# A change to a kernel

A Trainium2 kernel in raw Bass. Each change is traced through the code before it is run; then its result is given, and at the end why.

## The inputs

From the reference program:

~~~python
kernel_name = 'mk_decoder_postln_d1_seqx_r4_331bc4'
~~~

The reference program's inputs, by name, type and shape:

~~~text
x: float32 [16, 112, 1024]
ctx_4096: float32 [16, 375, 1024]
L0_attn_Wqkv: float32 [1024, 768]
L0_attn_bqkv: float32 [768]
L0_attn_Wo: float32 [256, 1024]
L0_attn_bo: float32 [1024]
L0_xattn_Wq: float32 [1024, 1024]
L0_xattn_bq: float32 [1024]
L0_xattn_Wk: float32 [1024, 1024]
L0_xattn_bk: float32 [1024]
L0_ffn_gate_qweight: int32 [128, 2752]
L0_ffn_gate_scales: float32 [8, 2752]
L0_ffn_gate_qzeros: int32 [8, 344]
L0_ffn_gate_g_idx: int32 [1024]
L0_ffn_up_qweight: int32 [128, 2752]
L0_ffn_up_scales: float32 [8, 2752]
L0_ffn_up_qzeros: int32 [8, 344]
L0_ffn_up_g_idx: int32 [1024]
L0_ffn_down_qweight: int32 [344, 1024]
L0_ffn_down_scales: float32 [21, 1024]
L0_ffn_down_qzeros: int32 [21, 128]
L0_ffn_down_g_idx: int32 [2752]
~~~

## The kernel

This version passes the check below. Parts that the changes do not touch are left out, as marked.

~~~python
from contextlib import ExitStack
import numpy as np
import concourse.bass as bass
from concourse import mybir
F32 = mybir.dt.float32
F16 = mybir.dt.float16
BF16 = mybir.dt.bfloat16
I32 = mybir.dt.int32
U32 = mybir.dt.uint32
ALU = mybir.AluOpType
ACT = mybir.ActivationFunctionType
AX = mybir.AxisListType
RMAX = bass.bass_isa.ReduceOp.max
P = 128
EPS = 1e-5
PASSES = ((0, 0), (0, 1), (1, 0))
def decoder_layer(nc, t_in, out):
    x_d, ctx_d = t_in["x"], t_in["ctx_4096"]
    NB, S, D = x_d.shape
    CTX = ctx_d.shape[1]
# ... lines 21 to 24 left out
    KC = D // P
    HC = HD // P
    GB = 4
    NG = NB // GB
    TG = GB * S
    NT = NB * S
    NI = -(-FF // P)
    FP = NI * P
# ... lines 33 to 35 left out
    CP = [min(P, CTX - c * P) for c in range(-(-CTX // P))]
    CC = len(CP)
    XS = 1024.0
# ... lines 39 to 43 left out
    assert NG == 4 and NB % GB == 0 and TG <= 512 and D == 2 * HALF and NI % 2 == 0 and TT % 2 == 0 and KC == 8 and LASTC == P // 2
    assert 4 * GU == 32 and 3 * GD <= 64 and GD <= 32 and FF // 8 * GU == 64 * QZ and GU * FF % P == 0 and FF % 64 == 0
    x1_d = nc.dram_tensor("x1_scratch", (NT, D), F32).ap()
    x2_d = nc.dram_tensor("x2_scratch", (NT, D), F32).ap()
    x1p_d = nc.dram_tensor("x1_parts_scratch", (NT, 2 * D), F16).ap()
    wd_d = nc.dram_tensor("down_weights_scratch", (NI - 2, P, 2 * D), F16).ap()
    h_d = nc.dram_tensor("h_scratch", (TT, P, NI, 2, P), F16).ap()
# ... lines 51 to 54 left out
    with ExitStack() as ctx:
# ... lines 56 to 60 left out
        arena = sb("arena", [P, ARENA // 4], F32)
        def carve(byte, shape, dt):
            size = {F32: 4, I32: 4, U32: 4, F16: 2, BF16: 2}[dt]
            n = int(np.prod(shape)) * size
            assert byte % 4 == 0 and n % 4 == 0 and byte + n <= ARENA, (byte, n)
            v = arena[:, byte // 4:(byte + n) // 4]
            if dt is not F32:
                v = v.bitcast(dt)
            if len(shape) == 2:
                v = v.rearrange("p (a b) -> p a b", b=shape[1])
            elif len(shape) == 3:
                v = v.rearrange("p (a b c) -> p a b c", b=shape[1], c=shape[2])
            elif len(shape) == 4:
                v = v.rearrange("p (a b c d) -> p a b c d", b=shape[1], c=shape[2], d=shape[3])
            return v
        at_x2t = 0
        at_tab = at_x2t + KC * NT * 4
        at_rest = at_tab + 4 * 2 * D + 2 * FP + 2 * 2 * D
        at_xs = at_rest
        at_xt = at_xs + 2 * D * 4
        at_yo = at_xt + KC * TG * 4
        at_gt = at_yo + 2 * D * 4
        at_m = at_gt + KC * TG * 4
        at_ctx = at_m + KC * D * 4
        at_ctxt = at_ctx + 3 * CC * D * 4
        CTXP = CC * P
        at_pt3 = at_ctxt + KC * CTXP * 4
        at_ub = at_pt3 + CC * S * 4
        x2t = carve(at_x2t, [2, KC, NT], F16)
        wk = carve(at_x2t, [KC, D], F32)
        wkp = carve(at_x2t + 8 * D, [KC, 2, D], F16)
        unread = carve(at_x2t + KC * D * 4, [2, D], F32)
        wq = [carve(at_xs + i * KC * P * 4, [KC, P], F32) for i in range(2)]
        wqx = [carve(at_xt + i * KC * P * 4, [2, KC, P], F16) for i in range(2)]
        sel = [carve(at_tab + m * 4 * P, [2, P], BF16) for m in range(2)]
        tabc = [carve(at_tab + 8 * P + s * 8 * P, [2, 2 * P], BF16) for s in range(2)]
        selc = carve(at_tab + 24 * P, [P], BF16)
        tab_d = carve(at_tab + 28 * P, [D], BF16)
        xr3 = carve(at_tab + 28 * P + 2 * D, [2, D], F32)
        g_f = carve(at_tab + 28 * P + 10 * D, [2 * S], F32)
        x1p = carve(at_tab + 28 * P + 2 * D, [2, 2, D], F16)
        assert at_tab + 28 * P + 10 * D + 8 * S <= at_rest
        yo = carve(at_yo, [2, D], F32)
        xtp = carve(at_xt, [2, KC, TG], F16)
        gtp = carve(at_gt, [2, KC, TG], F16)
        acc_u = carve(at_xt + 2 * KC * P * 4, [D], F32)
        assert at_xt + 2 * KC * P * 4 + 4 * D <= at_yo
        part = carve(at_ctxt + 8 * D, [D], F32)
        assert 12 * D <= KC * CTXP * 4
# ... lines 110 to 113 left out
        otp = carve(at_gt + (2 * HC + 2) * TG * 4, [2, HC, TG], F16)
        m32 = carve(at_m - 8 * D, [KC, D], F32)
        mp = carve(at_m, [KC, 2, D], F16)
        wqkv = carve(at_m - 2 * 3 * HD * 4, [KC, 3 * HD], F32)
        wqp = carve(at_m, [KC, 2, 3 * HD], F16)
        wo = carve(at_xs, [HC, D], F32)
        wop = carve(at_m + KC * 3 * HD * 4, [HC, 2, D], F16)
        xs = carve(at_ctx, [GB, D], F32)
        v_sb = carve(at_ctx + GB * D * 4, [GB, HD], F32)
# ... lines 123 to 133 stand in the diff
        at_tmp = at_ctx + (GB + 2) * D * 4 + HD * 4
        idx_b = carve(at_tmp, [2, D], BF16)
        idx_w = carve(at_tmp + 4 * D, [FF], BF16)
        assert at_tmp + 4 * D + 2 * FF <= at_ctxt
        at_low = at_x2t + (KC * D + 2 * KC * P) * 4
        flat = [t_in[f"L0_ffn_{m}_scales"].shape[0] * t_in[f"L0_ffn_{m}_scales"].shape[1] // P
                for m in ("gate", "up", "down")]
        NFL = sum(flat)
        at_fl = [sum(flat[:m]) for m in range(4)]
# ... lines 143 to 145 left out
        qz = [carve(at_low + 10 * NFL + 4 * sum(NZ[:m]), [NZ[m]], U32) for m in range(2)]
        at_zi = at_low + 10 * NFL + 4 * sum(NZ)
        z_int = [carve(at_zi + 32 * sum(NZ[:m]), [8 * NZ[m]], U32) for m in range(2)]
        at_zb = at_zi + 32 * sum(NZ)
        z_bf = [carve(at_zb + 16 * sum(NZ[:m]), [8 * NZ[m]], BF16) for m in range(2)]
        at_ix = at_zb + 16 * sum(NZ)
        NX = (2 * KC, FF // 64)
        x_int = [carve(at_ix + 8 * sum(NX[:m]), [NX[m]], I32) for m in range(2)]
        x_neg = [carve(at_ix + 8 * sum(NX[:m]) + 4 * NX[m], [NX[m]], F32) for m in range(2)]
        at_xb = at_ix + 8 * sum(NX)
        x_bf = [carve(at_xb, [NX[0]], BF16), carve(at_xb + 2 * NX[0], [NX[1] + 1], BF16)]
        sel_w = carve(at_xb + 2 * sum(NX) + 2, [FP], BF16)
        assert at_xb + 2 * sum(NX) + 2 + 2 * FP <= at_tab
        SUMS = KC * NT * 4
        xsum = [carve(at_rest + i * SUMS // 2, [2, KC, NF], F16) for i in range(2)]
        at_f = at_rest + SUMS
        wgu = [None, None]
        wgu[0] = carve(at_f, [4 * OPS, 2, P], F16)
        at_f += OPS * 8 * P * 2
        wf32 = carve(at_f, [OPS * HALF], F32)
# ... lines 166 to 173 stand in the diff
        at_f += NT * 4
        wgu[1] = carve(at_f, [4 * OPS, 2, P], F16)
        at_spare = at_f + 8 * D
        at_f += OPS * 8 * P * 2
        wds = [carve(at_f + i * 4 * D, [2, D], F16) for i in range(2)]
# ... lines 179 to 184 left out
        assert at_f + 6 * TG * 4 <= ARENA and at_f + 2 * TG * 4 <= ARENA - 4 * D
        at_pair = at_tab + 28 * P + 2 * D
        xab = [carve(at_pair + i * 4 * D, [D], F32) for i in range(2)]
        tsum = [wf32[:, 4 * HALF:4 * HALF + D], carve(ARENA - 4 * D, [D], F32)]
        xabp = [carve(at_spare, [2, D], F16), carve(at_pair + 8 * D, [2, D], F16)]
        assert at_pair + 12 * D <= at_rest
        NWT = 14
        wdt = [carve(at_rest + (1 - k) * SUMS // 2, [NWT // 2, 2, D], F16) for k in range(2)]
        wdb = carve(at_x2t + 16 * D, [NI - 2 - NWT, 2, D], F16)
        assert NWT * 4 * D <= SUMS and 16 * D + (NI - 2 - NWT) * 4 * D <= at_tab
# ... lines 195 to 200 left out
        ht = [carve(at, [NI, 2, P], F16) for at in (at_pair, at_rest + SUMS)]
        assert NI * 4 * P <= at_rest - at_pair and NI * 4 * P <= OPS * 8 * P * 2
# ... lines 203 to 217 left out
        amx, amr, pw, fac = col("amx", 3), col("amr", 3), col("pw", 4), col("fac", 3)
# ... lines 219 to 225 left out
        cmx, cm1, pwc = col("cmx", CC + 1), col("cm1"), col("pwc")
        fc, il, ia = col("fc", GB), col("il", GB), col("ia", GB)
# ... lines 228 to 234 left out
        assert used[0] <= 224, used[0]
# ... lines 236 to 242 left out
        s_w0 = sem("wqkv_low_chunks_in"); s_w1 = sem("wqkv_high_chunks_in"); s_wo = sem("wo_in")
# ... lines 244 to 250 left out
        s_wol = sem("wo_lo_ready")
# ... lines 252 to 256 left out
        s_ch = sem("ctx_hi_ready"); s_cl = sem("ctx_lo_ready"); s_cm = sem("ctx_max_ready")
        s_cr = sem("ctx_max_rows_in_psum"); s_cs = sem("ctx_max_step"); s_cf = sem("ctx_factor_step"); s_ixo = sem("safe_indices_out")
        s_sc = sem("down_selection_in"); s_selo = sem("down_selection_out")
        s_ub = sem("u_rows_in_psum"); s_pv = sem("bqbk_parts"); s_pu = sem("bqWk_parts"); s_uc = sem("Wqbk_parts")
# ... lines 261 to 274 left out
        s_tin = [sem(f"table_input{i}_in") for i in range(3)]; s_t = sem("table_step"); s_amx = sem("scale_max_all")
        s_tabo = sem("tables_out")
        s_cx = [sem(f"ctx_chunk{c}_in") for c in range(CC)]
        s_ct = [sem(f"ctxT_slot{i}_in") for i in range(2)]; s_due = sem("ctxT_due")
# ... lines 279 to 289 left out
        s_z = sem("no_low_part"); s_wh = sem("weights_hi_ready"); s_wl = sem("weights_lo_ready")
        s_uo = sem("last_up_copied"); s_gp = sem("gate_in_psum"); s_up = sem("up_in_psum")
        s_si = sem("silu_ready"); s_hf = sem("h_f32_ready"); s_hh = sem("h_hi_ready"); s_hl = sem("h_lo_ready")
        s_ho = [sem(f"h_out{i}") for i in range(2)]
        s_ht = [sem(f"hT_in{i}") for i in range(2)]; s_h0 = sem("hT_of_tile0_in")
# ... lines 295 to 300 stand in the diff
        s_wkl, KL0 = s_wpl, KC
        s_wqs, QS0 = s_xm, NG
        s_wqh, QH0 = s_xr1, NG
        s_wql, QL0 = s_wol, HC
        s_pr, PR0 = s_qk, 2 * HC * NG
# ... lines 306 to 317 left out
        def rows(ap, n):
            return ap[bass.ds(n * S, S), :]
        x_rows = x_d.rearrange("b s d -> (b s) d")
        NLN = 2 * NB
        NGATHER = 3 * NI - 1
        def down_no(i):
            if isinstance(i, int) and i >= NI - 2:
                return NGATHER - NI + i
# ... lines 326 to 339 stand in the diff
            return psum[:, 0:2048] if known(q, 2) else psum[:, 2048:4096]
        def mixed_banks(s, b):
            return [bk[(2 * s + 3 * b + k) % 4][:, 0:TG] for k in range(4)]
        NPAIR = NB // 2
# ... lines 344 to 349 left out
        T = {}
        @block.vector
        def _(dve):
            for i in range(2):
                dve.sem_inc(s_yout[i], 16)
                dve.sem_inc(s_x1o[i], 16)
                dve.sem_inc(s_ho[i], 32)
                dve.sem_inc(s_fin[i], 16)
            dve.sem_inc(s_hf, 2)
            dve.sem_inc(s_hl, 1)
            dve.sem_inc(s_hh, 1)
            def norm_stats(y, k, summed, first):
# ... lines 362 to 366 left out
                dve.sem_inc(s_seen, 1)
# ... lines 368 to 384 left out
            def x_max(g):
                for b in range(GB):
                    dve.wait_ge(s_xs[b], 16 * g + 16)
                dve.tensor_reduce(xmx[0:S, :], xs[0:S, :, :].rearrange("p b d -> p (b d)"), AX.X, ALU.max,
                                  apply_absolute_value=True).then_inc(s_xm, 1)
            def x_factor(g):
                k = [0]
                def step(ins):
                    ins.then_inc(s_xf1, 1)
# ... lines 394 to 396 left out
                if known(g, 1):
                    w_step(dve.tensor_reduce(xmr, bk[4][:, 0:P], AX.X, ALU.max))
# ... lines 399 to 402 left out
            def group_factors(g):
                k = [0]
                def step(ins):
                    ins.then_inc(s_gf, 1)
# ... lines 407 to 413 left out
            def self_attention(g, more, beside=()):
# ... lines 415 to 423 left out
                dve.tensor_reduce(mx1[0:S, :], bk[2][0:S, 0:TG].rearrange("p (b k) -> p b k", b=GB), AX.X,
# ... lines 425 to 472 left out
            def step(ins):
                ins.then_inc(s_t, 1)
                steps[0] += 1
                dve.wait_ge(s_t, steps[0])
            def table_rows():
                dve.wait_ge(s_tin[0], 144)
                for m in range(3):
                    step(dve.tensor_reduce(amx[:, m:m + 1], s_all[:, at_fl[m]:at_fl[m + 1]], AX.X, ALU.max,
                                           apply_absolute_value=True))
                T["amx"] = steps[0]
# ... lines 483 to 487 left out
                T["idx"] = steps[0]
            def row_numbers():
# ... lines 490 to 510 left out
                for j in range(8):
                    step(dve.memset(four[:, j:j + 1].bitcast(U32), 15 << (4 * j)))
            def table_parts():
                dve.wait_ge(s_amx, 1)
                step(dve.tensor_scalar(amr, amr, 1e-15, None, ALU.max))
                step(dve.tensor_tensor(ghu, amr[:, 0:1], amr[:, 1:2], ALU.mult))
                step(dve.tensor_scalar(pw[:, 0:3].bitcast(I32), amr.bitcast(I32), 0x7F800000, None, ALU.bitwise_and))
# ... lines 518 to 539 left out
                for s in range(2):
                    step(dve.memset(tabc[s].rearrange("p a b -> p (a b)").bitcast(U32), 0))
                step(dve.memset(tab_d.bitcast(U32), 0))
                T["parts"] = steps[0]
            def select():
# ... lines 545 to 551 left out
                T["sel"] = steps[0]
            w_steps = [0]
            def w_step(ins):
                ins.then_inc(s_wf1, 1)
# ... lines 556 to 562 left out
            def wo_split():
                dve.wait_ge(s_wo, 16)
                dve.tensor_reduce(wmx[:, 2:3], wo.rearrange("p c n -> p (c n)"), AX.X, ALU.max,
# ... lines 566 to 574 left out
            def w_max(h):
                dve.wait_ge((s_w0, s_w1)[h], 16)
                dve.tensor_reduce(wmx[:, h:h + 1], wqkv[:, h * KC // 2:(h + 1) * KC // 2, :].rearrange("p c f -> p (c f)"),
                                  AX.X, ALU.max, apply_absolute_value=True).then_inc(s_wm, 1)
            def weight_factors():
                dve.wait_ge(s_wb, WB0 + 2 * KC)
                for m in range(2):
                    w_step(dve.tensor_reduce(wbm[:, m:m + 1], wsum[:, m * KC:(m + 1) * KC], AX.X, ALU.max))
                T["wbm"] = w_steps[0]
# ... lines 584 to 590 left out
                T["fwb"] = w_steps[0]
            w_step(dve.memset(xmx, 0.0))
            w_step(dve.memset(xmb, 0.0))
            for b in range(GB):
                dve.wait_ge(s_xs[b], 16)
                w_step(dve.tensor_reduce(xmb[0:S, b:b + 1], xs[0:S, b, :], AX.X, ALU.max, apply_absolute_value=True))
            dve.tensor_reduce(xmx, xmb, AX.X, ALU.max).then_inc(s_xm, 1)
# ... lines 598 to 603 left out
            w_step(dve.tensor_reduce(wmr[:, 0:1], bk[5][:, 0:2 * P], AX.X, ALU.max))
            w_step(dve.tensor_scalar(pww[:, 0:1], wmr[:, 0:1], LOW1, None, ALU.max))
            w_factor(0)
            T["fw"] = w_steps[0]
# ... lines 608 to 616 left out
            w_step(dve.tensor_reduce(abv, vb_b, AX.X, ALU.max, apply_absolute_value=True))
            T["fwo"] = w_steps[0] + 4
# ... lines 619 to 629 left out
            def softmax_in(n, b):
                dve.wait_ge(s_re, n + 1)
                dve.tensor_scalar(rr[0:S, b:b + 1], rr[0:S, b:b + 1], c0[0:S, :], D ** -0.5, ALU.add,
                                  ALU.mult).then_inc(s_rb, 1)
                dve.wait_ge(s_l, n + 1)
                dve.wait_ge(s_rb, n + 1)
                dve.tensor_scalar(sp_[0:S, 0:CTX], bk[5][0:S, 0:CTX], il[0:S, b:b + 1], rr[0:S, b:b + 1],
# ... lines 637 to 645 stand in the diff
                    dve.wait_ge(s_cs, n + 1)
                    dve.tensor_reduce(cm1, cmx, AX.X, ALU.max).then_inc(s_cm, 1)
            def context_largest(n):
                dve.wait_ge(s_cr, n + 1)
                dve.tensor_reduce(pwc, rows_of_max[0 if known(n, 2) else 1], AX.X, ALU.max).then_inc(s_cf, 1)
            def context_factor(n, b, undo=True):
                k = [1]
                def step(ins):
                    ins.then_inc(s_cf, 1)
# ... lines 655 to 657 left out
                step(dve.tensor_scalar(pwc.bitcast(I32), pwc.bitcast(I32), 0x7F800000, None, ALU.bitwise_and))
                if undo:
                    dve.tensor_scalar(il[:, b:b + 1], pwc, ig, None, ALU.mult)
                dve.tensor_scalar(ia[:, b:b + 1], pwc, 2.0 ** -14 / XS, None, ALU.mult)
                step(dve.reciprocal(fc[:, b:b + 1], pwc))
# ... lines 663 to 669 stand in the diff
                for c in range(CC):
                    ins = dve.scalar_tensor_tensor(pt3[0:CP[c], 1, c, :], bk[4][0:CP[c], c * P:c * P + S], XS,
                                                   pt3[0:CP[c], 0, c, :], ALU.mult, ALU.subtract)
                ins.then_inc(s_pl, 1)
            def masked(q, kind, s, e):
                if kind < 2:
                    w = wf32[:, kind * D:(kind + 1) * D]
                    dve.wait_ge(s_qw[s], 32 * (e + 1))
                    if not isinstance(q, int) or q >= 2:
                        dve.wait_ge(s_wh, q - 1)
                        dve.wait_ge(s_wl, q - 1)
                    words = qw_first if known(q, 2) else qw[s]
                    dve.tensor_tensor(w.bitcast(U32).rearrange("p (j n) -> p j n", j=8),
                                      words[kind].unsqueeze(1).to_broadcast([P, 8, P]),
                                      four.bitcast(U32).unsqueeze(2).to_broadcast([P, 8, P]),
                                      ALU.bitwise_and).then_inc(s_dq, 1)
                else:
                    w = wbuf_d
                    dve.wait_ge(s_qd, 16 * (NI + 1) if is_last(e) else 16 * (e + 1))
                    dve.tensor_scalar(w.bitcast(U32), w.bitcast(U32), nib.bitcast(U32), 15,
                                      ALU.logical_shift_right, ALU.bitwise_and).then_inc(s_dq, 1)
            def scaled(q, kind, done=None):
# ... lines 692 to 699 left out
                dve.tensor_tensor(w, w.bitcast(U32), zeros, ALU.subtract).then_inc(s_dq, 1)
# ... lines 701 to 749 left out
            def cross_attention(g, more):
                for b, n, has in batches(g, more):
                    if not known(n, 1):
                        normalise(n - 1, (b + 3) % GB, n + 1 if has(1) else None)
                        if has(1):
                            context_lo(n + 1, (b + 1) % GB, 1)
                    softmax_in(n, b)
# ... lines 757 to 769 stand in the diff
                        hidden(0, 0)
                    add_attended(n, b)
                    if known(n, NB) and n == NB - 2:
                        dequant(1, 1, 0, 0)
                    if has(2):
# ... lines 775 to 777 left out
            def factor_step(ins):
                ins.then_inc(s_fs, 1)
                k[0] += 1
                dve.wait_ge(s_fs, k[0])
            def largest_of_m(lo, hi, to):
                dve.wait_ge(s_me, 2 + hi)
                factor_step(dve.tensor_reduce(mgp[:, to:to + 1], m32[:, lo:hi, :].rearrange("p a b -> p (a b)"), AX.X,
                                              ALU.max, apply_absolute_value=True))
            x1_lo(NB - 1, GB - 1)
            dve.memset(cxp[0][96:P, CC - 1, :, :], 0.0)
# ... lines 788 to 794 stand in the diff
            dve.memset(cxp[1][96:P, CC - 1, :, :], 0.0)
            context_largest(0)
            context_factor(0, 0, False)
            largest_of_m(0, 5, 0)
# ... lines 799 to 805 stand in the diff
            dve.tensor_reduce(mag[:, 0:1], mgp, AX.X, ALU.max).then_inc(s_mm, 1)
            dve.wait_ge(s_v2e, 1)
            dve.tensor_reduce(mag[:, 1:2], v2, AX.X, ALU.max, apply_absolute_value=True).then_inc(s_mm, 1)
            dve.wait_ge(s_mf, 1)
            factor_step(dve.tensor_scalar(magr[:, 0:1], magr[:, 0:1], LOW, None, ALU.max))
# ... lines 811 to 818 left out
            T["fm"], T["g"] = FM, k[0]
# ... lines 820 to 827 left out
            for c in range(CC):
# ... lines 829 to 967 left out
        def _(pool):
            pool.memset(ident[:], 1.0).then_inc(s_cc, 1)
            pool.memset(mhalf, -0.5).then_inc(s_const, 1)
            pool.iota(rowid.bitcast(I32), pattern=[[0, 1]], base=0, channel_multiplier=1).then_inc(s_const, 1)
            pool.memset(ones[:], 1.0).then_inc(s_const, 1)
            pool.wait_ge(s_cc, 1)
            pool.affine_select(out=ident[:], in_=ident[:], compare_op=ALU.is_equal, fill=0.0, base=0,
# ... lines 975 to 978 left out
            def x_largest(g):
                pool.wait_ge(s_xm, g + 1)
                pool.sem_inc(s_seen2, 1)
                pool.partition_all_reduce(xmr, xmx, P, RMAX).then_inc(s_xr1, 1)
# ... lines 983 to 985 left out
            def bq_wk(lo, hi):
                for c in range(lo, hi):
                    pool.tensor_tensor(part, wk[:, c, :], bqc[:, c:c + 1].to_broadcast([P, D]), ALU.mult).then_inc(s_pu, 1)
                    pool.wait_ge(s_pu, 2 * c + 1)
                    pool.tensor_tensor(acc_v, acc_v, part, ALU.add).then_inc(s_pu, 1)
                    pool.wait_ge(s_pu, 2 * c + 2)
# ... lines 992 to 994 left out
            def wq_lo(m, i):
                pool.wait_ge(s_wqh, QH0 + m + 1)
                pool.tensor_tensor(wqx[i][:, 1], wq[i], wqx[i][:, 0], ALU.subtract).then_inc(s_wql, 1)
            def wq_bk(m, i):
                pool.wait_ge(s_wqs, QS0 + m + 1)
                pool.tensor_tensor(part.rearrange("p (c x) -> p c x", c=KC), wq[i],
                                   bkc.unsqueeze(2).to_broadcast([P, KC, P]), ALU.mult).then_inc(s_uc, 1)
                for k, w in enumerate((D // 2, D // 4, D // 8)):
                    pool.wait_ge(s_uc, 4 * m + k + 1)
                    to = part[:, 0:w] if w > P else acc_u[:, bass.ds(m * P, P)]
# ... lines 1005 to 1024 stand in the diff
            pool.partition_all_reduce(wmr[:, 2:3], wmx[:, 2:3], P, RMAX).then_inc(s_wr, 1)
# ... lines 1026 to 1034 stand in the diff
            for k, w in enumerate((KC // 2, KC // 4, KC // 8)):
# ... lines 1036 to 1050 stand in the diff
            with pool.Fori(2, KC // 2) as e:
                for i in range(2):
                    wq_lo(2 * e + i, i)
                    wq_bk(2 * e + i, i)
            def g_lo(k, y, q):
# ... lines 1056 to 1058 left out
            def x2_lo(n):
                pool.wait_ge(s_hi, n + 1)
                pool.tensor_tensor(x2p[0:S, 1, :], x2f[0:S, :], x2p[0:S, 0, :], ALU.subtract).then_inc(s_lo, 1)
# ... lines 1062 to 1065 left out
            def low_part(q, s, kind, sums=False):
                pool.wait_ge(s_wh, q + 1)
                if kind == 2:
                    ins = pool.tensor_tensor(wds[s][:, 1, :], wbuf_d, wds[s][:, 0, :], ALU.subtract)
                elif sums:
                    low_of_operands(s, 4, OPS)
                    ins = low_of_operands(s, 2, 4)
                else:
                    ins = low_of_operands(s, 2 * kind, 2 * kind + 2)
                ins.then_inc(s_wl, 1)
            def cross_attention(g, more):
                for b, n, has in batches(g, more):
                    if not known(n, 1):
                        inverse_std(NB + n - 1, S)
                    if has(2):
# ... lines 1081 to 1086 left out
                    if has(2):
# ... lines 1088 to 1091 left out
            pool.partition_all_reduce(magr, mag, P, RMAX).then_inc(s_mf, 1)
# ... lines 1093 to 1151 left out
        def _(act):
            act.sem_inc(s_me, 2)
            def x_hi(g, places):
                for k in places:
                    act.wait_ge(s_xt, KC * g + k + 1)
                    act.activation(xtp[:, 0, KC - 1 - k, :], bk[xt_bank[k % 4]][:, 0:TG], ACT.Identity, scale=fx).then_inc(s_xh, 1)
            def x1_hi(n, b, filled):
                act.wait_ge(s_n, n + 1)
                act.wait_ge(s_x1o[b % 2], 16 * filled)
                act.activation(x1p[0:S, b % 2, 0, :], yo[0:S, b % 2, :], ACT.Identity, scale=XS).then_inc(s_x1h, 1)
            wq_v = t_in["L0_xattn_Wq"].rearrange("(p c) x -> p c x", c=KC)
            def load_wq(m, i):
                act.dma_start(wq[i], wq_v[:, :, bass.ds(m * P, P)]).then_inc(s_wq[i], 16)
# ... lines 1165 to 1181 left out
            def wk_hi(c):
                act.activation(wk[:, c, :], wk[:, c, :], ACT.Identity, scale=fwb[:, 0:1]).then_inc(s_wks, 1)
# ... lines 1184 to 1186 left out
                act.activation(wkp[:, c, 0, :], wk[:, c, :], ACT.Identity).then_inc(s_wkh, 1)
            def wq_hi(m, i, fills):
                act.wait_ge(s_wq[i], 16 * fills)
                act.activation(wq[i], wq[i], ACT.Identity, scale=fwb[:, 1:2]).then_inc(s_wqs, 1)
                act.wait_ge(s_wqs, QS0 + m + 1)
                act.activation(wqx[i][:, 0], wq[i], ACT.Identity).then_inc(s_wqh, 1)
            def m_chunk(e, i, more):
                m = 2 * e + i
                if more:
                    act.wait_ge(s_uc, 4 * m + 1)
                    act.wait_ge(s_wql, QL0 + m + 1)
                    load_wq(m + 2, i)
                act.wait_ge(s_m, m + 1)
                act.activation(m32[:, bass.ds(m, 1), :].rearrange("p a b -> p (a b)"),
                               psum[:, i * 1024:(i + 1) * 1024], ACT.Identity, scale=im).then_inc(s_me, 1)
                if more:
                    wq_hi(m + 2, i, KC // 2 + e + 2)
            def self_attention(g, more):
                act.wait_ge(s_gf, 5 * g + 5)
                for f in range(2 * HC):
                    act.wait_ge(s_qk, 2 * HC * g + f + 1)
                    act.activation(qkt[:, f, :], bk[2 + f % 2][:, 0:TG], ACT.Identity, scale=kq,
# ... lines 1209 to 1211 left out
                    if not more and f == 2:
                        act.wait_ge(s_wf1, T["fwb"])
# ... lines 1214 to 1221 left out
                if known(g, 1):
                    act.wait_ge(s_wf1, T["fwo"])
                    for c in range(HC):
                        act.activation(wop[:, c, 0, :], wo[:, c, :], ACT.Identity, scale=fww[:, 1:2]).then_inc(s_woh, 1)
# ... lines 1226 to 1237 left out
                for c in range(HC):
                    act.wait_ge(s_o, HC * g + c + 1)
                    act.activation(otp[:, 0, c, :], bk[3 - c][:, 0:TG], ACT.Identity, scale=fo).then_inc(s_oh, 1)
# ... lines 1241 to 1248 left out
                    sizes_of_wq(4 * g - 2)
                else:
                    wk_hi(0)
                    act.wait_ge(s_v, 2 * NG)
                    for i in range(2):
# ... lines 1254 to 1261 stand in the diff
            for k in range(KC):
                c = KC - 1 - k
                if k >= 2:
                    act.wait_ge(s_wpl, k - 1)
                act.activation(wqp[:, c, 0, :], wqkv[:, c, :], ACT.Identity, scale=fww[:, 0:1]).then_inc(s_wph, 1)
# ... lines 1267 to 1270 left out
            def g_out(k, y, q):
                act.wait_ge(s_g, k + 1)
                act.activation(gtp[:, 0, y, q * 2 * S:(q + 1) * 2 * S], bk[2 + y % 2][:, 0:2 * S], ACT.Identity,
                               scale=kg, bias=v2s[:, y:y + 1])
                if not known(k, 1):
                    act.wait_ge(s_gl, k)
                act.activation(g_f, bk[2 + y % 2][:, 0:2 * S], ACT.Identity, scale=kg,
                               bias=v2s[:, y:y + 1]).then_inc(s_ge, 1)
# ... lines 1279 to 1285 stand in the diff
                if not known(n, 1):
                    act.wait_ge(s_lo, n)
                act.activation(x2f[0:S, :].rearrange("p (c q) -> p c q", c=KC),
                               yo[0:S, b % 2, :].rearrange("p (q c) -> p c q", c=KC), ACT.Identity,
                               scale=XF).then_inc(s_x2f, 1)
# ... lines 1291 to 1293 left out
                act.activation(x2p[0:S, 0, :], x2f[0:S, :], ACT.Identity).then_inc(s_hi, 1)
            def probs_hi(n):
                act.wait_ge(s_pt3, n + 1)
                for c in range(CC):
                    ins = act.activation(pt3[0:CP[c], 0, c, :], bk[4][0:CP[c], c * P:c * P + S], ACT.Identity, scale=XS)
                ins.then_inc(s_ph, 1)
            def high_of_operands(s, lo, hi):
                return act.activation(wgu[s][:, lo * 4:hi * 4, 0, :],
                                      wf32[:, lo * HALF:hi * HALF].rearrange("p (c n) -> p c n", n=P), ACT.Identity)
            def high_part(q, s, kind, stored=None):
                act.wait_ge(s_wf, q + 1)
                if kind == 2:
                    if stored is not None:
                        act.wait_ge(s_wds[s], WS0 + 16 * stored)
                    act.activation(wds[s][:, 0, :], wbuf_d, ACT.Identity).then_inc(s_wh, 1)
                else:
                    high_of_operands(s, 2 * kind, 2 * kind + 2).then_inc(s_wh, 1)
            def hidden_hi(i, p):
# ... lines 1312 to 1316 left out
                act.activation(h_st[0:n, 0, t * TG:(t + 1) * TG], h_f[0:n, :], ACT.Identity).then_inc(s_hh, 1)
            def hidden(i, t):
# ... lines 1319 to 1323 left out
                if joint:
                    act.activation(up_c[0:n, :], bk[t % 2][P - n:P, 0:TG], ACT.Identity).then_inc(s_uo, 1)
                hidden_hi(i, t)
            def cross_attention(g, more):
                for b, n, has in batches(g, more):
# ... lines 1329 to 1331 left out
                    if has(2):
                        g_out(KC + 4 * n + 1, 4 * (b % 2) + 1, 1 - b // 2)
                    probs_hi(n)
                    if has(2):
# ... lines 1336 to 1343 left out
                    if has(2):
                        g_out(KC + 4 * n + 3, 4 * (b % 2) + 3, 1 - b // 2)
                        act.wait_ge(s_at, 2 * n + 2)
                        for c in range(CC):
                            context_hi(n + 2, (b + 2) % GB, c)
                    if has(3):
                        d = (b + 1) % GB
                        g_out(KC + 4 * n + 4, 4 * (d % 2), 1 - d // 2)
            with act.Fori(1, KC // 2 - 1) as e:
                for i in range(2):
                    m_chunk(e, i, True)
            m_chunk(KC // 2 - 1, 0, False)
            for c in range(CC):
                context_hi(0, 0, c)
            m_chunk(KC // 2 - 1, 1, False)
            act.wait_ge(s_v2, 1)
            act.activation(v2, bk[6][:, 0:KC], ACT.Identity)
            act.activation(c0[0:S, :], bk[6][0:S, KC:KC + 1], ACT.Identity).then_inc(s_v2e, 1)
            act.wait_ge(s_fs, T["fm"])
            act.wait_ge(s_me, KC + 2)
            for c in reversed(range(KC)):
                if c < KC - 2:
                    act.wait_ge(s_ml, KC - 2 - c)
                act.activation(mp[:, c, 0, :], m32[:, c, :], ACT.Identity, scale=fm).then_inc(s_mh, 1)
            act.wait_ge(s_fs, T["g"])
            act.wait_ge(s_tabo, 16 * 12)
            act.wait_ge(s_selo, 16)
            for y in range(KC):
                g_out(y, y, 0)
                if y == 0:
                    act.wait_ge(s_t, T["sel"])
                if y < CC:
# ... lines 1376 to 1383 left out
            def sum_hi(p):
                for i in (1, 0):
# ... lines 1386 to 1388 left out
                    act.activation(xabp[i][0:S, 0, :], tsum[i][0:S, :], ACT.Identity, scale=XF).then_inc(s_th, 1)
# ... lines 1390 to 1422 left out
            def first_copied(i, v, b, bank):
                act.wait_ge(s_pr, PR0 + 7 * v + 1)
                act.wait_ge(s_hf, 4 * i + 2 * b)
                act.activation(g_a[b], bank[0], ACT.Identity).then_inc(s_cp, 1)
# ... lines 1427 to 1458 left out
        def _(pe):
# ... lines 1460 to 1548 left out
            def m_chunk(e, i):
                pe.wait_ge(s_wql, QL0 + 2 * e + i + 1)
                pe.wait_ge(s_me, 2 * e + i + 1)
                for h in range(2):
                    mm = product(bk[2 * i + h], [(wqx[i][:, w, c, :], wkp[:, c, a, h * HALF:(h + 1) * HALF])
                                                 for c in range(KC) for w, a in PASSES])
                mm.then_inc(s_m, 1)
# ... lines 1556 to 1559 left out
            with pe.Fori(0, KC // 2 - 1) as e:
                for i in range(2):
                    m_chunk(e, i)
            largest_of_context(0)
            for i in range(2):
                m_chunk(KC // 2 - 1, i)
# ... lines 1566 to 1572 left out
            pe.wait_ge(s_uc, 4 * KC)
# ... lines 1574 to 1584 left out
            def logits(n, b):
                pe.wait_ge(s_ct[b % 2], 16 * CC * (n // 2 + 1))
                if b % 2 == 0:
                    pe.wait_ge(s_gl, KC + 4 * n)
                product(bk[5][0:S, 0:CTX], [(gtp[:, w, c, b * S:(b + 1) * S], cxt[b % 2][:, a, c, 0:CTX])
                                            for c in range(KC) for w, a in PASSES]).then_inc(s_l, 1)
            def probs_t(n):
# ... lines 1592 to 1594 left out
                for r in range(CC):
                    mm = pe.transpose(bk[4][0:CP[r], r * P:r * P + S], sp_[0:S, r * P:r * P + CP[r]],
                                      ident[0:S, 0:S])
                mm.then_inc(s_pt3, 1)
            def attended(n, b):
# ... lines 1600 to 1605 left out
                for h in range(2):
                    product(bk[6 + h][0:S, :], [(pt3[0:CP[r], w, r, :], cxp[b % 2][0:CP[r], r, a, h * HALF:(h + 1) * HALF])
                                                for r in range(CC) for w, a in PASSES]).then_inc(s_at, 1)
            def free_banks(q):
                if not isinstance(q, int) or q > 0:
# ... lines 1611 to 1634 left out
            def cross_attention(n):
# ... lines 1636 to 1647 left out
                if n == NB - 2:
                    pe.wait_ge(s_t, T["sel"])
# ... lines 1650 to 1680 left out
            def gather_down(q, i):
                pe.wait_ge(s_sc, 16 * (i + 1))
                free_banks(q)
                for h in range(2):
                    for k, base in enumerate((2048, 3072)):
                        rows_ = slice(64 * k, 64 * k + 64)
                        mm = pe.matmul(psum[:, base + h * HALF:base + (h + 1) * HALF], selc[rows_, :],
# ... lines 1688 to 1707 left out
            WEIGHTS = dict(G1=0, G2=1, S3=2, U2=3, S1=4, S2=5, S4=6)
# ... lines 1709 to 1715 left out
            def seventh(out, s, weights, rows_, b):
                at = 4 * WEIGHTS[weights]
                product(out, [(wgu[s][:, at + c, w, :], rows_operand(rows_, a, c, b))
# ... lines 1719 to 1806 left out
        def _(sp):
# ... lines 1808 to 1810 left out
            for h, landed in enumerate((s_w0, s_w1)):
# ... lines 1812 to 1816 left out
            for m, name in enumerate(("gate", "up", "down")):
                sp.dma_start(s_all[:, at_fl[m]:at_fl[m + 1]], t_in[f"L0_ffn_{name}_scales"].rearrange(
                    "g n -> (g n)").rearrange("(p c) -> p c", p=P)).then_inc(s_tin[0], 16)
                zeros = t_in[f"L0_ffn_{name}_qzeros"].rearrange("g n -> (g n)").bitcast(U32)
# ... lines 1821 to 1860 left out
            sp.wait_ge(s_t, T["idx"])
# ... lines 1862 to 1871 left out
            sp.dma_start(idx_w, idx_d[2 * D:].partition_broadcast(P)).then_inc(s_tin[1], 16)
            self_attention(NG - 1, False, False)
            for i in range(2):
                sp.wait_ge(s_yout[i], 16 * (NB // 2 + 1))
# ... lines 1876 to 1895 stand in the diff
                for m in range(2):
                    sp.dma_start(tabr_d[m, k * GU:(k + 1) * GU, :].rearrange("g n -> (g n)").rearrange("(p c) -> p c", p=P),
                                 parts[:, k, at_fl[m]:at_fl[m + 1]]).then_inc(s_tabo, 16)
                sp.dma_start(dtab_d[k * GD:(k + 1) * GD, :].rearrange("g n -> (g n)").rearrange("(p c) -> p c", p=P),
# ... lines 1900 to 1905 left out
            sp.wait_ge(s_t, T["sel"])
# ... lines 1907 to 1910 left out
            for i in range(2):
                sp.wait_ge(s_x1o[i], 16 * (NB // 2 + 1))
            for n in range(2):
                load_residual(n, n)
# ... lines 1915 to 1921 stand in the diff
            sp.wait_ge(s_selo, 16)
            load_x1t(0)
            sp.wait_ge(s_ub, 1)
            for c in range(CC):
# ... lines 1926 to 1931 left out
            def load_x2t(n):
                sp.wait_ge(s_lo, n + 1)
                sp.dma_start_transpose(x2t.rearrange("p l k t -> p (l k) t")[:, :, bass.ds(n * S, S)],
                                       x2p[0:S, :, :].rearrange("p l d -> p (l d)")).then_inc(s_x2t, 16)
            def load_chunk(i, s, w):
                for m, name in enumerate(("gate", "up")):
                    to = qw[s][m][:, 0:w] if w == P else qw[s][0][:, m * w:(m + 1) * w]
                    if known(i, 1):
                        to = qw_first[m]
                    sp.dma_start(to, t_in[f"L0_ffn_{name}_qweight"][:, bass.ds(i * P, w)].bitcast(
                        U32)).then_inc(s_qw[s], 16)
                for r in range(4):
                    for lo, hi in ((0, 3 * GU), (3 * GU, 4 * GU)):
                        at = 0 if lo == 0 else P
                        sp.dma_start(tabc[s][32 * r + lo:32 * r + hi, :, at:at + w],
                                     tabr_d[:, lo:hi, bass.ds(i * P, w)].rearrange("m g c -> g m c")).then_inc(s_tc[s], 16)
            def cross_attention(g, more):
                for b, n, has in batches(g, more):
# ... lines 1950 to 1959 stand in the diff
                        if not known(n, 1):
# ... lines 1961 to 1966 stand in the diff
                    if not has(1):
                        sp.wait_ge(s_l, NB)
                        load_chunk(1, 1, P)
                    if not known(n, 1):
                        load_x2t(n - 1)
                    if has(2):
# ... lines 1973 to 1980 left out
            def load_down(i, w):
                rows8 = t_in["L0_ffn_down_qweight"][bass.ds(i * (P // 8), w // 8), :]
                for at in range(0, P, w):
                    sp.dma_start(wbuf_d.bitcast(I32)[at:at + w, :], rows8.unsqueeze(1).to_broadcast([w // 8, 8, D])
                                 ).then_inc(s_qd, 16)
                sp.dma_start(selc, seld_d[bass.ds(i, 1)].rearrange("o q c -> q (o c)")).then_inc(s_sc, 16)
# ... lines 1987 to 1989 left out
            def store_wd(i, s):
                sp.dma_start(wd_d[bass.ds(i, 1)].rearrange("o p x -> p (o x)"),
# ... lines 1992 to 2009 left out
            def store_h(i, u):
                half = slice(u * TT // 2, (u + 1) * TT // 2)
                for l in range(2):
                    of = h_st[:, l, u * NT // 2:(u + 1) * NT // 2].rearrange("p (t c) -> p t c", c=P)
                    to = h_d[half, :, bass.ds(i, 1), l, :].rearrange("t p o c -> p t (o c)")
# ... lines 2015 to 2050 left out
            def mixed_chunk(i, s, w_next):
# ... lines 2052 to 2055 left out
                sp.sem_inc(s_due, 1)
# ... lines 2057 to 2060 left out
                for u, p in ((1, 2), (0, 3)):
                    sp.wait_ge(s_hh, 4 * i + p + 2)
                    sp.wait_ge(s_hl, 4 * i + p + 2)
                    sp.sem_inc(s_due, 1)
# ... lines 2065 to 2089 left out
            def load_tile(tile, s):
                most = (2 * NI - 1) * P
                sp.dma_start(ht[s].rearrange("p i l c -> p (i l c)")[:, 0:most],
                             h_d[bass.ds(tile, 1)].rearrange("o p i l c -> p (o i l c)")[:, 0:most]).then_inc(s_ht[s], 16)
            def load_x2(tile, s):
                sp.dma_start(xf[s], x2_d[bass.ds(tile * P, P), :]).then_inc(s_xf[s], 16)
# ... lines 2096 to 2099 left out
            def down_tile(tile, s, more):
# ... lines 2101 to 2106 left out
                sp.dma_start(out_rows[bass.ds(tile * P, P), :], yf[s]).then_inc(s_fin[s], 16)
# ... lines 2108 to 2132 left out
~~~

## The check

Each version is built for the chip and then run in the instruction-level simulator with its race detector on. The run must end, and the outputs must be finite and agree with the reference within bounds. A version can fail by a data race, a semaphore race, a deadlock, NaN or inf, wrong values, a read of memory that it has not written, or a refusal by the build. The simulator fills memory that was never written with NaN and refuses most reads of bytes that still belong to an earlier tile. The race detector takes semaphore waits and drains, with what follows from them, as order. Queue order serves between TensorE's matmuls and transposes, except in the row-tile case below; on another engine it does not order a compute instruction's write after an earlier compute instruction's read, whatever the distance. It also counts as data races, when nothing orders them, two engines on one PSUM bank and 32-partition quadrant, reads included; two matmuls from different row tiles of one tiling mode into one bank and quadrant; and two Pool instructions in which different Q7 cores both read or both write the same 16 partitions, the cores being counted from each operand's start partition. A wait on an engine's compute instruction covers its earlier compute instructions. Most reads of SBUF or PSUM bytes last written under another tensor's name are refused, padding included.

## Change 1, to the kernel above

~~~diff
--- before.py
+++ after.py
@@ -123,11 +123,14 @@
         bo_b = carve(at_ctx + (GB + 1) * D * 4, [D], F32)
         vb_b = carve(at_ctx + (GB + 2) * D * 4, [HD], F32)
         xr = carve(at_ctxt, [2, D], F32)
-        x2p = carve(at_xs, [2, D], F16)
-        x2f = carve(at_xs + 4 * D, [D], F32)
-        cx = carve(at_ctx, [CC, D], F32)
+        SPARE = at_tab + 28 * P + 10 * D + 8 * S
+        over = SPARE + 4 * D - at_rest
+        assert 0 <= over and over % 32 == 0
+        x2p = carve(at_xs + over, [2, D], F16)
+        x2f = carve(at_xs + over + 4 * D, [D], F32)
+        cx = [carve(at_ctx + c * 4 * D, [D], F32) for c in range(CC)] + [carve(SPARE, [D], F32)]
         cxp = [carve(at_ctx + (1 + i) * CC * D * 4, [CC, 2, D], F16) for i in range(2)]
-        cxt = [carve(at, [2, KC, CTXP], F16) for at in (at_ctxt, at_xt)]
+        cxt = [carve(at, [2, KC, CTXP], F16) for at in (at_ctxt, at_xt + over)]
         x1t = x2t
         pt3 = carve(at_pt3, [2, CC, S], F16)
         u_b = carve(at_ub, [D], F32)
@@ -166,8 +169,8 @@
         at_f += OPS * HALF * 4
         qw = [[carve(at_f + (s * 2 + m) * 4 * P, [P], U32) for m in range(2)] for s in range(2)]
         at_f += 16 * P
-        qw_first = [carve(at_xt + KC * CTXP * 4 + m * 4 * P, [P], U32) for m in range(2)]
-        assert at_xt + KC * CTXP * 4 + 8 * P <= at_yo
+        qw_first = [carve(at_xt + over + KC * CTXP * 4 + m * 4 * P, [P], U32) for m in range(2)]
+        assert at_xt + over + KC * CTXP * 4 + 8 * P <= at_yo
         wbuf_d = carve(at_f, [D], F32)
         at_f += 4 * D
         h_st = carve(at_f, [2, NT], F16)
@@ -295,6 +298,7 @@
         s_xf = [sem(f"x2_in{i}") for i in range(2)]
         s_d = sem("down_in_psum"); s_y5 = sem("sum5_ready"); s_n5 = sem("rows5_normalised")
         s_fin = [sem(f"final_out{i}") for i in range(2)]
+        s_cx = s_cx + [s_w0]
         s_wb, WB0 = s_wr, 3
         s_wks, KS0 = s_wph, KC
         s_wkh, KH0 = s_wm, 3
@@ -326,14 +330,18 @@
             return 3 * i + 4
         def is_last(i):
             return isinstance(i, int) and i == NI - 1
-        def chunk_in(n, c):
-            return (32 if c == CC - 1 else 16) * (n + 1)
+        def chunk_in(n, b, c):
+            at = CC * b + c
+            return (0, 0, 0, 16)[at % 4] + 16 * (n - b) + sum(32 if k % CC == CC - 1 else 16
+                                                              for k in range(at % 4, at + 1, 4))
         def known(n, limit):
             return isinstance(n, int) and n < limit
         def batches(g, has):
             for b in range(GB):
                 n = g * GB + b
                 yield b, n, (lambda k, b=b: has or b + k < GB)
+        def chunk_of(b, c):
+            return cx[(CC * b + c) % 4]
         def mixed(i):
             return not isinstance(i, int) or NP <= i < NI - 1
         def strips_of(q):
@@ -637,9 +645,9 @@
                                   ALU.mult, ALU.add).then_inc(s_le, 1)
                 dve.wait_ge(s_le, n + 1)
                 dve.tensor_reduce(nm3[0:S, :], sp_[0:S, 0:CTX], AX.X, ALU.max, negate=True).then_inc(s_lm, 1)
-            def context_max(n, c):
-                dve.wait_ge(s_cx[c], chunk_in(n, c))
-                ins = dve.tensor_reduce(cmx[0:CP[c], c:c + 1], cx[0:CP[c], c, :], AX.X, ALU.max,
+            def context_max(n, b, c):
+                dve.wait_ge(s_cx[(CC * b + c) % 4], chunk_in(n, b, c))
+                ins = dve.tensor_reduce(cmx[0:CP[c], c:c + 1], chunk_of(b, c)[0:CP[c], :], AX.X, ALU.max,
                                         apply_absolute_value=True)
                 if c == CC - 1:
                     ins.then_inc(s_cs, 1)
@@ -663,7 +671,7 @@
                 step(dve.tensor_scalar(fc[:, b:b + 1], fc[:, b:b + 1], 2.0 ** 14, None, ALU.mult))
             def context_lo(n, b, c):
                 dve.wait_ge(s_ch, CC * n + c + 1)
-                dve.scalar_tensor_tensor(cxp[b % 2][0:CP[c], c, 1, :], cx[0:CP[c], c, :], fc[0:CP[c], b:b + 1],
+                dve.scalar_tensor_tensor(cxp[b % 2][0:CP[c], c, 1, :], chunk_of(b, c)[0:CP[c], :], fc[0:CP[c], b:b + 1],
                                          cxp[b % 2][0:CP[c], c, 0, :], ALU.mult, ALU.subtract).then_inc(s_cl, 1)
             def probs_lo(n):
                 dve.wait_ge(s_ph, n + 1)
@@ -757,13 +765,13 @@
                     if has(1) and not known(n, 1):
                         context_lo(n + 1, (b + 1) % GB, 2)
                     if has(2):
-                        context_max(n + 2, 0)
+                        context_max(n + 2, (b + 2) % GB, 0)
                     if has(1):
                         row_term(n + 1, (b + 1) % GB)
                     probs_lo(n)
                     if has(2):
-                        context_max(n + 2, 1)
-                        context_max(n + 2, 2)
+                        context_max(n + 2, (b + 2) % GB, 1)
+                        context_max(n + 2, (b + 2) % GB, 2)
                     if known(n, NB) and n == NB - 2:
                         dequant(0, 0, 0, 0)
                     if known(n, NB) and n == NB - 1:
@@ -788,7 +796,7 @@
             factor_step(dve.memset(cmx, 0.0))
             factor_step(dve.memset(cmx[:, CC:], LOW))
             for c in range(CC):
-                context_max(0, c)
+                context_max(0, 0, c)
             row_numbers()
             table_parts()
             select()
@@ -799,7 +807,7 @@
             for c in range(CC):
                 context_lo(0, 0, c)
             for c in range(CC):
-                context_max(1, c)
+                context_max(1, 1, c)
             largest_of_m(5, 7, 1)
             context_largest(1)
             largest_of_m(7, 8, 2)
@@ -1005,20 +1013,24 @@
                     pool.tensor_tensor(to, part[:, 0:w], part[:, w:2 * w], ALU.add).then_inc(s_uc, 1)
                 pool.wait_ge(s_uc, 4 * m + 4)
             def self_attention(g, more, largest=True):
+                if g == 2:
+                    bq_wk(KC // 2, 3 * KC // 4)
                 if more and largest:
                     x_largest(g + 1)
-                if known(g, 3) and g > 0:
-                    bq_wk((g - 1) * KC // 2, g * KC // 2)
+                if g == 1:
+                    bq_wk(KC // 4, KC // 2)
+                if g == 2:
+                    bq_wk(3 * KC // 4, KC)
                 for b in range(GB):
                     if b + 1 < GB:
                         add_bo(g, b + 1)
                     elif more:
                         add_bo(g + 1, 0)
                     inverse_std(g * GB + b, S)
-                    if not more and 1 <= b < GB - 1:
-                        wq_bk(b - 1, b - 1)
+                    if not more and b < 2:
+                        wq_lo(b, b)
                     if not more and b == GB - 2:
-                        wq_lo(2, 0)
+                        wq_bk(0, 0)
             pool.wait_ge(s_const, 4)
             pool.partition_all_reduce(unused, mhalf, P, RMAX).then_inc(s_seen2, 1)
             pool.wait_ge(s_wm, 3)
@@ -1026,9 +1038,6 @@
             pool.wait_ge(s_bo, 16)
             add_bo(0, 0)
             self_attention(0, True)
-            x_largest(2)
-            pool.wait_ge(s_t, T["amx"])
-            pool.partition_all_reduce(amr, amx, P, RMAX).then_inc(s_amx, 1)
             pool.wait_ge(s_wk, 48)
             pool.memset(acc_v, 0.0).then_inc(s_pv, 1)
             pool.tensor_tensor(pc, bqc, bkc, ALU.mult).then_inc(s_pv, 1)
@@ -1036,15 +1045,19 @@
                 pool.wait_ge(s_pv, k + 2)
                 pool.tensor_tensor(pc[:, 0:w], pc[:, 0:w], pc[:, w:2 * w], ALU.add).then_inc(s_pv, 1)
             pool.wait_ge(s_pv, 5)
+            bq_wk(0, KC // 4)
+            x_largest(2)
+            pool.wait_ge(s_t, T["amx"])
+            pool.partition_all_reduce(amr, amx, P, RMAX).then_inc(s_amx, 1)
             self_attention(1, True, False)
             self_attention(2, True)
             pool.wait_ge(s_wf1, T["wbm"])
             pool.partition_all_reduce(wbr, wbm, P, RMAX).then_inc(s_wb, 1)
             for c in reversed(range(KC)):
                 wk_lo(c)
-            for i in range(2):
-                wq_lo(i, i)
             self_attention(NG - 1, False)
+            wq_lo(2, 0)
+            wq_bk(1, 1)
             wq_bk(2, 0)
             wq_lo(3, 1)
             wq_bk(3, 1)
@@ -1254,8 +1267,8 @@
                         wq_hi(i, i, KC // 2 + 1)
                 for b in range(GB - 2 if more else GB):
                     x1_hi(g * GB + b, b, 2 * g + b // 2 + 1)
-                    if not more and b % 2 == 0:
-                        m_chunk(0, b // 2, True)
+                    if not more and b >= 2:
+                        m_chunk(0, b - 2, True)
             act.wait_ge(s_xf1, 4)
             x_hi(0, range(KC))
             act.wait_ge(s_wf1, T["fw"])
@@ -1279,7 +1292,7 @@
             def context_hi(n, b, c):
                 if c == 0:
                     act.wait_ge(s_cf, 4 * n + 4)
-                act.activation(cxp[b % 2][0:CP[c], c, 0, :], cx[0:CP[c], c, :], ACT.Identity,
+                act.activation(cxp[b % 2][0:CP[c], c, 0, :], chunk_of(b, c)[0:CP[c], :], ACT.Identity,
                                scale=fc[0:CP[c], b:b + 1]).then_inc(s_ch, 1)
             def x2_hi(n, b):
                 act.wait_ge(s_n, NB + n + 1)
@@ -1876,20 +1889,17 @@
             def load_residual(n, b):
                 sp.dma_start(xr3[0:S, b % 2, :], rows(x1_d, n)).then_inc(s_xr3[b % 2], 16)
             ctx_rows = ctx_d.rearrange("b s d -> (b s) d")
-            def load_ctx(n, c):
+            def load_ctx(n, b, c):
                 base = n * CTX + c * P
                 if c < CC - 1:
-                    sp.dma_start(cx[:, c, :], ctx_rows[bass.ds(base, P), :]).then_inc(s_cx[c], 16)
+                    sp.dma_start(chunk_of(b, c), ctx_rows[bass.ds(base, P), :]).then_inc(s_cx[(CC * b + c) % 4], 16)
                     return
                 even = CP[c] // 16 * 16
-                sp.dma_start(cx[0:even, c, :], ctx_rows[bass.ds(base, even), :]).then_inc(s_cx[c], 16)
-                sp.dma_start(cx[even:CP[c], c, :], ctx_rows[bass.ds(base + even, CP[c] - even), :]).then_inc(s_cx[c], 16)
-            def next_ctx(n):
-                for c in range(CC):
-                    if not (isinstance(n, int) and n == 0):
-                        sp.wait_ge(s_cl, CC * (n - 1) + c + 1)
-                    load_ctx(n, c)
-            next_ctx(0)
+                sp.dma_start(chunk_of(b, c)[0:even, :], ctx_rows[bass.ds(base, even), :]).then_inc(s_cx[(CC * b + c) % 4], 16)
+                sp.dma_start(chunk_of(b, c)[even:CP[c], :], ctx_rows[bass.ds(base + even, CP[c] - even), :]).then_inc(s_cx[(CC * b + c) % 4], 16)
+            for c in range(CC):
+                load_ctx(0, 0, c)
+            load_ctx(1, 1, 0)
             store_parts(NB - 1, (NB - 1) % 2)
             sp.wait_ge(s_t, T["parts"])
             for k in range(3):
@@ -1915,7 +1925,9 @@
             def load_cxt(c, s):
                 sp.dma_start_transpose(cxt[s].rearrange("p l k t -> p (l k) t")[:, :, c * P:(c + 1) * P],
                                        cxp[s][:, c, :, :].rearrange("p l d -> p (l d)")).then_inc(s_ct[s], 16)
-            next_ctx(1)
+            for c in range(1, CC):
+                sp.wait_ge(s_cl, c)
+                load_ctx(1, 1, c)
             sp.wait_ge(s_m, KC)
             sp.wait_ge(s_uc, 4 * KC)
             sp.wait_ge(s_pu, 2 * KC)
@@ -1950,10 +1962,9 @@
                     if known(n, NB) and n == NB - 2:
                         load_chunk(0, 0, P)
                     for c in range(CC):
-                        if has(1):
-                            sp.wait_ge(s_cl, CC * (n + 1) + c + 1)
                         if has(2):
-                            load_ctx(n + 2, c)
+                            sp.wait_ge(s_cl, CC * (n + 1) + c)
+                            load_ctx(n + 2, (b + 2) % GB, c)
                         if c == 0 and not known(n, 1):
                             store_x2(n - 1, (b + 1) % 2)
                     if has(1):
@@ -1961,6 +1972,8 @@
                             sp.wait_ge(s_l, n)
                         else:
                             sp.wait_ge(s_v, 2 * NG)
+                        sp.sem_inc(s_due, 1)
+                        sp.wait_ge(s_cl, CC * (n + 2))
                         sp.sem_inc(s_due, 1)
                         for c in range(CC):
                             load_cxt(c, (b + 1) % 2)
~~~

### Trace

1. Hunks in order.
 - Carving: new `SPARE`, `over`; `x2p`, `x2f` and `cxt[1]` shift by `over`; `cx` becomes four slots, three at `at_ctx` and one at `SPARE`.
 - `qw_first` shifts by `over`, with its assert.
 - `s_cx` gains `s_w0` as fourth semaphore.
 - `chunk_in` takes `b`; new `chunk_of`.
 - DVE `context_max` and `context_lo`, and their callers, index by slot.
 - Pool: `bq_wk`, `x_largest(2)`, `wq_lo` and `wq_bk` are reordered.
 - ACT: `m_chunk(0, ...)` moves to `b >= 2`; `context_hi` reads the slot.
 - SP: `load_ctx` by slot; chunk 0 of batch 1 is loaded at once; later waits on `s_cl` change; a wait is added before `load_cxt`.

2. Slot arithmetic. The calls with c = 0, 1, 2 make CC = 3, and GB = 4, so a group holds 12 chunks. 12 % 4 = 0, so the slot is (3n + c) % 4 in every group. Chunk j reuses the slot of chunk j - 4. For `load_ctx(n + 2, (b + 2) % GB, c)`, j = 3(n + 2) + c, so `s_cl` must reach j - 3 = 3(n + 1) + c; the line is `sp.wait_ge(s_cl, CC * (n + 1) + c)`. For batch 1, c = 1 and 2, the need is c, and `sp.wait_ge(s_cl, c)` gives it. Reuse among context chunks is ordered.

3. Semaphore counts. Last chunks fall at 2, 5, 8 and 11, which are slots 2, 1, 0 and 3, so each slot gains 16 + 16 + 32 = 64 per group. `16 * (n - b)` = 64g agrees. Slot 3 starts at 16 because `s_w0` already carried the weight load: chunk 3 waits for 16 + 16 = 32. Middle trip, n = 5, b = 1, c = 2: at = 5, slot 1, value 64 + 16 + 32 = 112; the loads before it in slot 1 are chunk 1 (16) and chunk 5 (32) of group 0, chunk 9 (16), then 16 and 32 again, total 112. Correct. The wait `s_w0 >= 16` in `w_max` is long past once SP has waited for every `s_yout`. No semaphore fault here.

4. Extent of the new slot. `at_rest` = `at_tab` + 12D + 2FP. `SPARE + 4 * D` = `at_tab` + 28P + 14D + 8S. With D = 1024 (D // P = KC = 8) and P = 128, `over` = 5632 + 8S - 2FP. Is it zero? The asserts give `4 * GU == 32`, so GU = 8 groups over D, or 128 rows a group, and `3 * GD <= 64`, so GD is at most 21. At that same group size FF is at most 2688; FP = NI * P with NI even then gives FP at most 2560, and `over` at least 512 + 8S, above zero. GD's definition itself is left out, but the shifts in the diff also have a purpose only for a positive `over`.

5. What lies in those bytes? `at_xs = at_rest`, and `wq = [carve(at_xs + i * KC * P * 4, [KC, P], F32) ...]`. So `wq[0]` is `at_rest` to `at_rest` + 4096, and the last `over` bytes of `cx[3]` are the first `over` bytes of `wq[0]`, on all 128 partitions. `x2p`, `x2f` and `cxt[1]` were moved out of the way; `wq` was not. The question is whether `wq[0]` is still live when `cx[3]` is first written.

6. First write of `cx[3]`. SP runs `self_attention(NG - 1, False, False)`, waits for `s_yout[i]` at 16 * (NB // 2 + 1), then issues `load_ctx(0, 0, c)` for three chunks and `load_ctx(1, 1, 0)`. Here at = 3 and `chunk_of(1, 0)` is `cx[3]`. The lines between are all printed in the diff and hold no further wait. `sp.wait_ge(s_m, KC)` and `sp.wait_ge(s_uc, 4 * KC)`, which would show the Wq chunks finished, come after it on SP.

7. Uses of `wq[0]` after that. It carries m = 0, 2, 4, 6. ACT's `m_chunk` does `load_wq(m + 2, i)`: m = 2 is loaded in `m_chunk(0, 0)`, m = 4 in the first trip of `act.Fori(1, KC // 2 - 1)`, m = 6 in the next. `wq_hi` rewrites it in place, and Pool reads it in `wq_lo` and `wq_bk`, up to the last trip of `Fori(2, KC // 2)`. Are these all before the s_yout counts? On Pool the last `inverse_std` of self-attention precedes `wq_lo(2, 0)`, `wq_bk(1, 1)` and `wq_bk(2, 0)`; nothing printed makes the row stores wait for them. SP's self-attention body is left out, but the later explicit waits for `s_m` and `s_uc` are where the printed code learns that the Wq work has ended.

8. Reverse direction: does any user of `wq[0]` wait for the `cx[3]` load? Its increment goes to `s_w0`, and the printed waiter for 32 is DVE's `context_max(1, 1, 0)`, after `context_lo(0, 0, c)`. `load_wq(4, 0)` waits for `s_uc` and `s_wql`; `wq_hi(4, 0, ...)` for `s_wq[0]` and then `s_wqs`; Pool's `wq_bk` for `s_wqs` and then `s_uc`. None follows from the context load. So the SP DMA write and the ACT-queue DMA write of m = 4 or 6 share bytes with no order in either direction. The Trainium skill's DMA page says DMAs on different queues run on the same engines without order and that only the completion semaphore orders them. This is a data race.

9. Values too: Wq would overwrite columns of the context chunk, or the reverse. That is the same cause, seen later than the conflicting access itself.

10. Pool and ACT reordering. `bq_wk` covers 0-2, 2-4, 4-6 and 6-8, whole. `wq_bk` stays in order 0, 1, 2, 3, and so does `wq_lo`. ACT `m_chunk(0, 0)` at b = 2 needs `s_uc` 1, from `wq_bk(0, 0)` after `inverse_std` of b = 2; Pool's `wq_lo(2, 0)` needs `wq_hi(2, 0)` from that same chunk. `m_chunk(0, 1)` needs `s_uc` 5 from `wq_bk(1, 1)`, which follows `wq_lo(2, 0)`. No cycle shows.

11. Remaining SP lines. `sp.wait_ge(s_cl, CC * (n + 2))` before `load_cxt` asks for all three low parts of batch n + 1, which is the right count. Any consumers of `s_due` would be in lines left out, so nothing is claimed for them.

12. Weighing. Slot counts, semaphore totals and Pool order hold. The new slot's tail lies on `wq[0]`, and the early load of batch 1's chunk 0 precedes the waits that would retire it. The forecast is a data race between that context load and the Wq loads, scaling or reads during the m chunks; the race is met before any output is compared.

Verdict before the run: it fails with a data race (chance of passing: 6 in 100).

### Result

The version failed with a data race.

~~~text
RaceCondition: Single-core race (core 0)
WRITE(arena) without proper synchronization with prior op READ(arena) which is Pool instruction #95, but this WRITE is only synchronized with Pool instructions through #94. The current op is SDMA packets on HWDGE queue of SP (qSPDynamicHW) engines 0,1,2,3,4,5,6,7,8,9,10,11,12,13,14,15 (#97 on engine 0).
Prior Instruction I-2901 :  PL TensorTensor wait:S[x_max_all]>=7 out=[dt.float16@arena_set+42752:[[103936, 128], [1, 1024]]] in=[dt.float32@arena_set+18816:[[51968, 128], [1, 1024]], dt.float16@arena_set+41728:[[103936, 128], [1, 1024]]] op=AluOpType.subtract  update:S[wo_lo_ready]++1
Current Instruction I-10970 :  SP DMACopy out=[dt.float32@arena_set+18016:[[51968, 128], [1, 1024]]] in=[dt.float32@in_ctx_4096_set+384000:[[1024, 128], [1, 1024]]] queue=qSPDynamicHW mode=Copy oob_is_err=True cce_op=AluOpType.bypass single_packet=False ant_dge_precooked=True  update:S[wqkv_low_chunks_in]+=16
~~~

## Trying a fix

Steps 5 to 8 found it. Pool #95 waits for `QH0 + m + 1` = 7, hence `wq_lo(2, 0)`, reading `wq[0]` at word 18816; `load_ctx(1, 1, 0)` writes words 18016 to 19039. That load must follow `wq[0]`'s last reader, `wq_bk(6, 0)`: `s_uc` at 4 * 6 + 1.

~~~diff
--- before.py
+++ after.py
@@ -1900,5 +1900,4 @@
             for c in range(CC):
                 load_ctx(0, 0, c)
-            load_ctx(1, 1, 0)
             store_parts(NB - 1, (NB - 1) % 2)
             sp.wait_ge(s_t, T["parts"])
@@ -1926,4 +1925,6 @@
                 sp.dma_start_transpose(cxt[s].rearrange("p l k t -> p (l k) t")[:, :, c * P:(c + 1) * P],
                                        cxp[s][:, c, :, :].rearrange("p l d -> p (l d)")).then_inc(s_ct[s], 16)
+            sp.wait_ge(s_uc, 4 * (KC - 2) + 1)
+            load_ctx(1, 1, 0)
             for c in range(1, CC):
                 sp.wait_ge(s_cl, c)
~~~

At `s_uc` 25 the first product of `wq_bk(6, 0)` has ended. Pool's earlier reads, and through `s_wqh` the ACT scaling and the last Wq load, lie behind it. The wait needs only ACT and Pool, so no cycle shows; `s_w0` still reaches 32 for `context_max(1, 1, 0)`. The remaining risk is a left-out user of the slot or of the 896 shifted bytes, or a fault that the early race hid. Chance of passing: 79 in 100.

The patched version passed the check.

The run confirms the cure: the context load now follows the reads of `wq[0]`, though the patched version was not run on a chip. It gives up the early fill of the fourth slot, and chunks 1 and 2 of batch 1 queue behind the new wait; later reuse of the slots stays. "needs only ACT and Pool" is false: `wq_hi(6, 0)` follows `act.wait_ge(s_m, m + 1)`, so PE too. "the last Wq load" holds for `wq[0]` alone; m = 7 goes to `wq[1]`.

## Why change 1 failed

The rule, from the check's text, is that only semaphore waits and drains, with what follows from them, order one engine's write after another engine's read: they must cover the last reader of the bytes. The `s_yout` waits reached Pool's work only up to the instruction before that read. Before the change `cx` lay wholly at `at_ctx`, away from `wq`, so the early loads needed no wait on the Wq work.

A chip could be harmed: the Trainium skill's DMA page orders dependent transfers only by completion semaphores, and `load_wq(4, 0)` and `load_wq(6, 0)` would likely overwrite the chunk's tail (not run).

The trace in hindsight. Steps 5 to 7 decided it. Step 7 named `wq_lo(2, 0)` as unordered with the stores, and that is the message's read; step 8 put the load against the later Wq loads, a further pair of the same cause that the message does not name.

Step 4 is false: "FP at most 2560, and `over` at least 512 + 8S". The message's offsets with NB = 16 give S = 112 and FP = 2816, so `over` = 5632 + 896 - 5632 = 896, exactly 8S. That step took FF, whose definition is left out, as at most 21 whole groups; its sign held. Step 7 left open what SP's left-out self-attention body waits for; the message shows that it does not cover this read. The pass of the patched version bears out steps 2, 3 and 10 on slot reuse, counts and the reordering, as far as one run of them together can.

To carry over. When a buffer gains a slot whose bytes run into a neighbour, list every other tensor carved there, not only those that the change moves, and check through the waits that the first write to the slot comes after the last access of each earlier user, and that each later user's first write comes after the slot's last access.
